# A change to a kernel

A Trainium2 kernel in Tile for eight cores. Each change is traced through the code before it is run; then its result is given, and at the end why.

## The reference

~~~python
import numpy as np
import jax
import jax.numpy as jnp
def _softmax(x, axis=-1):
    return jax.nn.softmax(x, axis=axis)
def _gelu(x):
    return jax.nn.gelu(x, approximate=True)
def _silu(x):
    return jax.nn.silu(x)
def _sigmoid(x):
    return jax.nn.sigmoid(x)
def _layernorm(x, axis=-1, eps=1e-05):
    m = jnp.mean(x, axis=axis, keepdims=True)
    v = jnp.var(x, axis=axis, keepdims=True)
    return (x - m) / jnp.sqrt(v + eps)
def _scatter_add(tgt, idx, src, axis=0):
    return tgt.at[idx].add(src)
def _segment_sum(src, seg, n):
    return jax.ops.segment_sum(src, seg, n)
kernel_name = 'mk_xattn_ffn_d1_seqx_r8_ecbbb5'
def setup_float32(seed: int=0):
    np.random.seed(seed)
    _w = jnp.asarray
    def _rec_inputs():
        import jax
        import jax.numpy as jnp
        _rk = jax.random.key(0)
        x = -0.000125 + 0.9999 * jax.random.normal(jax.random.fold_in(_rk, 1), (64, 128, 128), jnp.float32)
        _lenS = 128 - jax.random.randint(jax.random.fold_in(_rk, 7), (64,), 0, max(1, 128 // 4) + 1, jnp.int32)
        _lenS2 = 77 - jax.random.randint(jax.random.fold_in(_rk, 8), (64,), 0, max(1, 77 // 4) + 1, jnp.int32)
        _ctx_768P = jax.random.normal(jax.random.fold_in(_rk, 11), (64, 16, 96), jnp.float32)
        _ctx_768c = jax.random.dirichlet(jax.random.fold_in(_rk, 511), 0.3 * jnp.ones((16,), jnp.float32), (64, 77))
        _ctx_768t = jnp.einsum('bsk,bkd->bsd', _ctx_768c, _ctx_768P)
        _ctx_768t = _ctx_768t * jax.lax.rsqrt(jnp.mean(jnp.square(_ctx_768t)) + 1e-12) * 0.953939
        ctx_768 = 0.00272024 + 0.999456 * (_ctx_768t + 0.3 * jax.random.normal(jax.random.fold_in(_rk, 611), (64, 77, 96), jnp.float32))
        return (x, ctx_768)
    x, ctx_768 = _rec_inputs()
    def _L0_xattn_setup():
        import jax, jax.numpy as jnp
        import numpy as np
        HEADS = 16
        DIM_HEAD = 64
        SCALE = DIM_HEAD ** (-0.5)
        QUERY_DIM = 128
        CONTEXT_DIM = 96
        INNER_DIM = HEADS * DIM_HEAD
        key = jax.random.key(0)
        ks = jax.random.split(key, 7)
        B, Nq, Nk = (8, 512, 77)
        x = jax.random.normal(ks[0], (B, Nq, QUERY_DIM), dtype=jnp.float32)
        context = jax.random.normal(ks[1], (B, Nk, CONTEXT_DIM), dtype=jnp.float32)
        Wq = jax.random.normal(ks[2], (QUERY_DIM, INNER_DIM), dtype=jnp.float32) * QUERY_DIM ** (-0.5)
        Wk = jax.random.normal(ks[3], (CONTEXT_DIM, INNER_DIM), dtype=jnp.float32) * CONTEXT_DIM ** (-0.5)
        Wv = jax.random.normal(ks[4], (CONTEXT_DIM, INNER_DIM), dtype=jnp.float32) * CONTEXT_DIM ** (-0.5)
        Wo = jax.random.normal(ks[5], (INNER_DIM, QUERY_DIM), dtype=jnp.float32) * INNER_DIM ** (-0.5)
        bo = jnp.zeros((QUERY_DIM,), dtype=jnp.float32)
        return {'x': x, 'context': context, 'Wq': Wq, 'Wk': Wk, 'Wv': Wv, 'Wo': Wo, 'bo': bo}
    _L0_xattn_all = _L0_xattn_setup()
    _L0_xattn_in = {k: v for k, v in _L0_xattn_all.items() if k in ('Wq', 'Wk', 'Wv', 'Wo', 'bo')}
    del _L0_xattn_all
    def _L0_ffn_setup():
        import jax, jax.numpy as jnp
        import numpy as np
        HIDDEN = 128
        INNER = 512
        def _weight_quant(w):
            scale = 1.0 / jnp.clip(jnp.mean(jnp.abs(w)), 1e-05)
            wq = jnp.clip(jnp.round(w * scale), -1.0, 1.0) / scale
            return w + jax.lax.stop_gradient(wq - w)
        def _act_quant(x):
            scale = 127.0 / jnp.clip(jnp.max(jnp.abs(x), axis=-1, keepdims=True), 1e-05)
            xq = jnp.clip(jnp.round(x * scale), -128.0, 127.0) / scale
            return x + jax.lax.stop_gradient(xq - x)
        def _bitlinear(x, w):
            return jnp.einsum('bsi,oi->bso', _act_quant(x), _weight_quant(w))
        key = jax.random.key(0)
        k0, k1, k2, k3 = jax.random.split(key, 4)
        x = jax.random.normal(k0, (4, 256, HIDDEN), dtype=jnp.float32)
        w_gate = jax.random.normal(k1, (INNER, HIDDEN), dtype=jnp.float32) / np.sqrt(HIDDEN)
        w_up = jax.random.normal(k2, (INNER, HIDDEN), dtype=jnp.float32) / np.sqrt(HIDDEN)
        w_down = jax.random.normal(k3, (HIDDEN, INNER), dtype=jnp.float32) / np.sqrt(INNER)
        return {'x': x, 'w_gate': w_gate, 'w_up': w_up, 'w_down': w_down}
    _L0_ffn_all = _L0_ffn_setup()
    _L0_ffn_in = {k: v for k, v in _L0_ffn_all.items() if k in ('w_gate', 'w_up', 'w_down')}
    del _L0_ffn_all
    return {'x': x, 'ctx_768': ctx_768, 'L0_xattn_Wq': _L0_xattn_in['Wq'], 'L0_xattn_Wk': _L0_xattn_in['Wk'], 'L0_xattn_Wv': _L0_xattn_in['Wv'], 'L0_xattn_Wo': _L0_xattn_in['Wo'], 'L0_xattn_bo': _L0_xattn_in['bo'], 'L0_ffn_w_gate': _L0_ffn_in['w_gate'], 'L0_ffn_w_up': _L0_ffn_in['w_up'], 'L0_ffn_w_down': _L0_ffn_in['w_down']}
def reference_float32(x, ctx_768, L0_xattn_Wq, L0_xattn_Wk, L0_xattn_Wv, L0_xattn_Wo, L0_xattn_bo, L0_ffn_w_gate, L0_ffn_w_up, L0_ffn_w_down):
    import jax
    import jax.numpy as jnp
    def _L0_xattn_ref(x, context, Wq, Wk, Wv, Wo, bo):
        import jax, jax.numpy as jnp
        import numpy as np
        HEADS = 16
        DIM_HEAD = 64
        SCALE = DIM_HEAD ** (-0.5)
        QUERY_DIM = 128
        CONTEXT_DIM = 96
        INNER_DIM = HEADS * DIM_HEAD
        B, Nq, _ = x.shape
        Nk = context.shape[1]
        q = x @ Wq
        k = context @ Wk
        v = context @ Wv
        q = q.reshape(B, Nq, HEADS, DIM_HEAD).transpose(0, 2, 1, 3)
        k = k.reshape(B, Nk, HEADS, DIM_HEAD).transpose(0, 2, 1, 3)
        v = v.reshape(B, Nk, HEADS, DIM_HEAD).transpose(0, 2, 1, 3)
        sim = jnp.einsum('bhid,bhjd->bhij', q, k) * SCALE
        attn = jax.nn.softmax(sim, axis=-1)
        out = jnp.einsum('bhij,bhjd->bhid', attn, v)
        out = out.transpose(0, 2, 1, 3).reshape(B, Nq, INNER_DIM)
        return out @ Wo + bo
    def _L0_ffn_ref(x, w_gate, w_up, w_down):
        import jax, jax.numpy as jnp
        import numpy as np
        HIDDEN = 128
        INNER = 512
        def _weight_quant(w):
            scale = 1.0 / jnp.clip(jnp.mean(jnp.abs(w)), 1e-05)
            wq = jnp.clip(jnp.round(w * scale), -1.0, 1.0) / scale
            return w + jax.lax.stop_gradient(wq - w)
        def _act_quant(x):
            scale = 127.0 / jnp.clip(jnp.max(jnp.abs(x), axis=-1, keepdims=True), 1e-05)
            xq = jnp.clip(jnp.round(x * scale), -128.0, 127.0) / scale
            return x + jax.lax.stop_gradient(xq - x)
        def _bitlinear(x, w):
            return jnp.einsum('bsi,oi->bso', _act_quant(x), _weight_quant(w))
        gate = jax.nn.silu(_bitlinear(x, w_gate))
        up = _bitlinear(x, w_up)
        return _bitlinear(gate * up, w_down)
    x = x + _L0_xattn_ref(_layernorm(x, axis=-1), ctx_768, L0_xattn_Wq, L0_xattn_Wk, L0_xattn_Wv, L0_xattn_Wo, L0_xattn_bo)
    x = x + _L0_ffn_ref(_layernorm(x, axis=-1), L0_ffn_w_gate, L0_ffn_w_up, L0_ffn_w_down)
    return x
_drawn_inputs = setup_float32
def setup_float32(seed=0):
    import zlib
    import numpy as np
    out = dict(_drawn_inputs(seed))
    spreads = {'L0_xattn_bo': (0.0, 0.1)}
    factors = {}
    for name, (base, spread) in spreads.items():
        noise = np.random.default_rng([zlib.crc32(name.encode()), seed]).standard_normal(out[name].shape)
        drawn = base * np.exp(spread * noise) if base else spread * noise
        out[name] = jnp.asarray(drawn.astype(out[name].dtype))
    for name, factor in factors.items():
        out[name] = (out[name] * factor).astype(out[name].dtype)
    return out
def setup_inputs():
    return {k: jnp.asarray(v).astype(jnp.bfloat16) for k, v in setup_float32(0).items()}
def reference(**inputs):
    out = reference_float32(**{k: v.astype(jnp.float32) for k, v in inputs.items()})
    return jax.tree.map(lambda v: v.astype(jnp.bfloat16), out)
~~~

## The kernel

This version passes the check below.

~~~python
import concourse.bass as bass
import concourse.replica_groups as rg
from concourse import mybir
from concourse.masks import make_identity
BF = mybir.dt.bfloat16
F16 = mybir.dt.float16
F32 = mybir.dt.float32
I32 = mybir.dt.int32
ALU = mybir.AluOpType
ACTF = mybir.ActivationFunctionType
AX = mybir.AxisListType
ET = mybir.EngineType
ALL = ("core_a", "core_b", "hbm")
G = 4
NK = 77
LIMIT = 1e25
RND = 1536.0
def input_shard_spec():
    return {"x": (ALL, None, None), "ctx_768": (ALL, None, None)}
def peer(arm, logical):
    node = arm.node_id_4
    dst = rg.logical_to_physical_core_id(logical % 128, node)
    a = rg.CoreAddress.from_physical(dst)
    return a.pnc, a.rid, rg.get_dma_mask_from_physical(arm.pa.phys, dst)
def arrivals(arm):
    base, node = arm.logical - arm.logical % 8, arm.node_id_4
    me = rg.logical_to_physical_core_id(base % 128, node)
    return sum(
        rg.get_dma_mask_from_physical(rg.logical_to_physical_core_id((base + r) % 128, node), me).bit_count()
        for r in range(1, 8)
    )
def kernel(tc, ins, outs):
    nc = tc.nc
    out = outs[0]
    V, A, P, T, S = nc.vector, nc.scalar, nc.gpsimd, nc.tensor, nc.sync
    from contextlib import ExitStack
    with ExitStack() as es:
        cst = es.enter_context(tc.sbuf_pool(name="cst", bufs=1))
        wk = es.enter_context(tc.sbuf_pool(name="wk", bufs=3))
        ps = es.enter_context(tc.psum_pool(name="ps", bufs=2))
        recv = [cst.tile([128, 7, 256], BF, name=f"recv{g}") for g in range(G)]
        x_sb = cst.tile([128, G, 2, 128], BF, name="x_sb")
        ctx_sb = cst.tile([128, 5, 96], BF, name="ctx_sb")
        wq_sb = cst.tile([128, 1024], BF, name="wq_sb")
        wk_sb = cst.tile([128, 1024], BF, name="wk_sb")
        wv_sb = cst.tile([128, 1024], BF, name="wv_sb")
        wo_sb = cst.tile([128, 8, 128], BF, name="wo_sb")
        bo_sb = cst.tile([128, 128], BF, name="bo_sb")
        wf_sb = cst.tile([128, 3, 512], BF, name="wf_sb")
        x_v = ins["x"].rearrange("(g b) t d -> g (b t) d", g=G).rearrange("g (p j) d -> p g j d", j=2)
        c_v = ins["ctx_768"].rearrange("b k c -> (b k) c")
        S.dma_start(out=x_sb[:, 0:1], in_=x_v[:, 0:1])
        A.dma_start(out=ctx_sb[:, 0:4], in_=c_v[0:512].rearrange("(c p) d -> p c d", p=128))
        A.dma_start(out=ctx_sb[0:104, 4], in_=c_v[512:616])
        S.dma_start(out=wk_sb[0:96], in_=ins["L0_xattn_Wk"][:, :])
        S.dma_start(out=x_sb[:, 1:G], in_=x_v[:, 1:G])
        S.dma_start(out=wq_sb[:], in_=ins["L0_xattn_Wq"][:, :])
        A.dma_start(out=wv_sb[0:96], in_=ins["L0_xattn_Wv"][:, :])
        S.dma_start(out=wo_sb[:], in_=ins["L0_xattn_Wo"].rearrange("(c p) o -> p c o", p=128))
        S.dma_start(out=bo_sb[:], in_=ins["L0_xattn_bo"].rearrange("(o d) -> o d", o=1).to_broadcast([128, 128]))
        S.dma_start(out=wf_sb[:, 0], in_=ins["L0_ffn_w_gate"].rearrange("(p c) d -> p (c d)", c=4))
        S.dma_start(out=wf_sb[:, 1], in_=ins["L0_ffn_w_up"].rearrange("(p c) d -> p (c d)", c=4))
        S.dma_start(out=wf_sb[:, 2], in_=ins["L0_ffn_w_down"][:, :])
        idb = cst.tile([128, 128], BF, name="idb")
        make_identity(nc, idb[:])
        idh = cst.tile([128, 128], F16, name="idh")
        one0 = cst.tile([128, 128], BF, name="one0")
        V.memset(one0[:], 1.0)
        onef = cst.tile([128, 128], F32, name="onef")
        P.memset(onef[:], 1.0)
        avg = cst.tile([128, 128], BF, name="avg")
        V.memset(avg[:], 1.0 / 128)
        mhalf = cst.tile([128, G, 2], F32, name="mhalf")
        V.memset(mhalf[:], -0.5)
        wake = cst.tile([128, 1], F32, name="wake")
        A.activation(wake[:], one0[:, 0:1], ACTF.Exp)
        xnT = cst.tile([128, G, 256], BF, name="xnT")
        ctxT = cst.tile([128, 616], BF, name="ctxT")
        V.memset(wk_sb[96:128], 0.0)
        V.memset(wv_sb[96:128], 0.0)
        V.memset(ctxT[96:128], 0.0)
        QT = cst.tile([128, G, 8, 256], BF, name="QT")
        KT = cst.tile([128, G, 8, 154], BF, name="KT")
        VV = cst.tile([128, 8, 16, 66], BF, name="VV")
        V.memset(VV[64:128, 0:2], 0.0)
        ptb = [cst.tile([128, 2, 4, 128], BF, name=f"ptb{i}") for i in range(3)]
        V.memset(ptb[0][64:128], 0.0)
        P.memset(ptb[1][64:128], 0.0)
        P.memset(VV[0:NK, 0:2, :, 64:65], 1.0)
        P.tensor_copy(idh[:], idb[:])
        den = cst.tile([128, 8, 2, 2, 4], F32, name="den")
        x1 = cst.tile([128, G, 2, 128], F32, name="x1")
        wgu = cst.tile([128, 2, 512], BF, name="wgu")
        wd = cst.tile([128, 4, 128], BF, name="wd")
        xo = cst.tile([128, G, 256], BF, name="xo")
        ot = cst.tile([128, G, 8, 2, 2, 64], BF, name="ot")
        mv1 = cst.tile([128, G, 2, 2], F32, name="mv1")
        rs1 = cst.tile([128, G, 2], F32, name="rs1")
        nb1 = cst.tile([128, G, 2], F32, name="nb1")
        def evac(eng, dst, src):
            if eng is A:
                A.copy(dst, src)
            else:
                V.tensor_copy(dst, src)
        def stats(dst, src, nm):
            st = wk.tile([128, 2, 6], F32, name=f"st_{nm}", tag="st")
            for j in range(2):
                V.bn_stats(st[:, j], src[:, j])
            for j in range(2):
                V.bn_aggr(dst[:, j], st[:, j])
        st1 = cst.tile([128, G, 2, 6], F32, name="st1")
        def ln1_stats(g):
            for j in range(2):
                V.bn_stats(st1[:, g, j], x_sb[:, g, j])
            for j in range(2):
                V.bn_aggr(mv1[:, g, j], st1[:, g, j])
        def ln1_rstd(gs):
            V.tensor_scalar(rs1[:, gs], mv1[:, gs, :, 1], 1e-5, None, ALU.add)
            P.tensor_tensor(rs1[:, gs], rs1[:, gs], mhalf[:, gs], ALU.pow)
        def ln1_shift(gs):
            V.scalar_tensor_tensor(nb1[:, gs], mv1[:, gs, :, 0], -1.0, rs1[:, gs], ALU.mult, ALU.mult)
        xns = {}
        def ln1_apply(g, eng):
            xn = wk.tile([128, 2, 128], BF, name=f"xn{g}", tag="xn")
            for j in range(2):
                eng.tensor_scalar(xn[:, j], x_sb[:, g, j], rs1[:, g, j:j + 1], nb1[:, g, j:j + 1], ALU.mult, ALU.add)
            xns[g] = xn
        def ln1_t(g):
            xn = xns.pop(g)
            pt = ps.tile([128, 2, 128], BF, name=f"xt{g}", tag="sm", bufs=3)
            for j in range(2):
                T.transpose(pt[:, j], xn[:, j], idb[:])
            V.tensor_copy(xnT[:, g], pt[:].rearrange("p j t -> p (j t)"))
        def ctx_t():
            pt = ps.tile([96, 616], BF, name="ctxT_ps", tag="sm", bufs=3)
            for c in range(5):
                n = 128 if c < 4 else 104
                T.transpose(pt[:, c * 128:c * 128 + n], ctx_sb[0:n, c], idb[0:n, 0:n])
            A.copy(ctxT[0:96], pt[:])
        def qt(g, c, eng):
            pq = ps.tile([128, 2, 256], F32, name=f"q{g}{c}", tag="sm", bufs=3)
            for i in range(2):
                T.matmul(pq[:, i], wq_sb[:, bass.ts(2 * c + i, 128)], xnT[:, g], start=True, stop=True)
            evac(eng, QT[:, g, 2 * c:2 * c + 2], pq[:])
        def kt(g, c, eng):
            n = 3 if c < 2 else 2
            pk = ps.tile([128, 3, 154], F32, name=f"k{g}{c}", tag="sm", bufs=3)
            for i in range(n):
                T.matmul(pk[:, i], wk_sb[:, bass.ts(3 * c + i, 128)], ctxT[:, g * 154:(g + 1) * 154], start=True, stop=True)
            evac(eng, KT[:, g, 3 * c:3 * c + n], pk[:, 0:n])
        def vv(b, i, eng):
            pv = ps.tile([NK, 512], F32, name=f"v{b}{i}", tag="sm", bufs=3)
            T.matmul(pv[:], ctxT[:, b * NK:(b + 1) * NK], wv_sb[:, bass.ts(i, 512)], start=True, stop=True)
            evac(eng, VV[0:NK, b, 8 * i:8 * i + 8, 0:64], pv[:].rearrange("k (h d) -> k h d", d=64))
        pts, ons, pTs = {}, {}, {}
        sps, oks = {}, {}
        def scores(n):
            b, c = divmod(n, 2)
            g, hb = divmod(b, 2)
            sp = [ps.tile([NK, 4, 128], F32, name=f"s{n}{s}", tag="s", bufs=3) for s in range(2)]
            for i in range(4):
                for s in range(2):
                    pr = 4 * c + i
                    rows = slice(64 * s, 64 * s + 64)
                    T.matmul(
                        sp[s][:, i].rearrange("k (j p) -> k j p", j=2),
                        KT[rows, g, pr, hb * NK:(hb + 1) * NK],
                        QT[rows, g, pr].rearrange("d (j h p) -> d j h p", j=2, h=2)[:, :, hb],
                        start=True, stop=True,
                    )
            sps[n] = sp
        def expo(n, s):
            A.activation(ptb[n % 3][0:NK, s], sps[n][s][:], ACTF.Exp, scale=0.125)
        def heads_mm(n, s):
            b, c = divmod(n, 2)
            pt = ptb[n % 3]
            o = ps.tile([128, 4, 65], F32, name=f"o{n}{s}", tag="o", bufs=2)
            for i in range(4):
                T.matmul(o[:, i], pt[:, s, i], VV[:, b, 2 * (4 * c + i) + s, 0:65], start=True, stop=True)
            V.reciprocal(den[:, b, c, s], o[:, :, 64])
            oks[n, s] = o
        def heads_norm(n, s, eng=V):
            b, c = divmod(n, 2)
            o = oks.pop((n, s))
            if c == 0 and s == 0:
                ons[b] = wk.tile([128, 2, 4, 2, 64], BF, name=f"on{b}", tag="on")
            if eng is A:
                for i in range(4):
                    A.mul(ons[b][:, c, i, s], o[:, i, 0:64], den[:, b, c, s, i:i + 1])
            else:
                src = o[:, :, 0:64]
                if eng is P:
                    raw = wk.tile([128, 4, 64], F32, name=f"raw{n}{s}", tag="raw")
                    A.copy(raw[:], src)
                    src = raw[:]
                eng.tensor_tensor(
                    ons[b][:, c, :, s], src,
                    den[:, b, c, s].unsqueeze(2).to_broadcast([128, 4, 64]), ALU.mult,
                )
            if c == 1 and s == 1:
                g, hb = divmod(b, 2)
                ob = ons.pop(b)
                for j in range(2):
                    S.dma_start_transpose(
                        out=ot[:, g, :, j, hb],
                        in_=ob[64 * j:64 * j + 64].rearrange("p c i s d -> p (c i s d)"),
                    )
        xb = cst.tile([128, 2, 2, 128], F32, name="xb")
        def bias(g):
            for j in range(2):
                P.tensor_tensor(xb[:, g, j], x_sb[:, g, j], bo_sb[:], ALU.add)
        ys = {}
        def wo_mm(g, j):
            if j == 0:
                ys[g] = ps.tile([128, 2, 128], F32, name=f"y{g}", tag="sm", bufs=3)
            if g >= 2:
                T.matmul(ys[g][:, j], idb[:], x_sb[:, g, j], start=True, stop=False)
                T.matmul(ys[g][:, j], avg[:], bo_sb[:], start=False, stop=False)
            for pr in range(8):
                T.matmul(ys[g][:, j], ot[:, g, pr, j].rearrange("p h t -> p (h t)"), wo_sb[:, pr], start=pr == 0 and g < 2, stop=pr == 7)
        def wo_add(g):
            if g < 2:
                V.tensor_tensor(x1[:, g], ys[g][:], xb[:, g], ALU.add)
            else:
                A.copy(x1[:, g], ys[g][:])
        asum = cst.tile([128, 3], F32, name="asum")
        wm = cst.tile([128, 4], F32, name="wm")
        wr = cst.tile([128, 3], F32, name="wr")
        wc = cst.tile([128, 4], F32, name="wc")
        t1s = []
        def ternary_sum(w):
            V.tensor_reduce(asum[:, w:w + 1], wf_sb[:, w], AX.X, ALU.add, apply_absolute_value=True)
        def ternary_mean():
            msum = ps.tile([128, 3], F32, name="msum", tag="sm", bufs=3)
            T.matmul(msum[:], onef[:], asum[:], start=True, stop=True)
            V.tensor_scalar(wm[:, 0:3], msum[:], 1.0 / 65536, 1e-5, ALU.mult, ALU.max)
        def ternary_mean2():
            V.reciprocal(wr[:], wm[:, 0:3])
            P.tensor_tensor(wm[:, 3:4], wm[:, 1:2], wm[:, 2:3], ALU.mult)
            P.tensor_scalar(wc[:, 0:4], wm[:, 0:4], 1.0 / 127, 0.0, ALU.mult, ALU.add)
            P.tensor_scalar(wc[:, 1:2], wr[:, 1:2], 1e-5, 0.0, ALU.mult, ALU.add)
            for w in range(3):
                t1 = wk.tile([128, 512], F16, name=f"t1{w}", tag="t1")
                P.tensor_scalar(t1[:], wf_sb[:, w], wr[:, w:w + 1], RND, ALU.mult, ALU.add)
                t1s.append(t1)
        def ternary_clip(w):
            V.tensor_scalar(t1s[w][:], t1s[w][:], RND + 1.0, RND - 1.0, ALU.min, ALU.max)
        def ternary_b(w):
            t1 = t1s[w]
            pw = ps.tile([128, 4, 128], F16, name=f"pw{w}", tag="sm", bufs=3)
            for c in range(4):
                src = t1[:, bass.ts(c, 128)] if w < 2 else t1[:].rearrange("o (p c) -> o c p", c=4)[:, c]
                T.transpose(pw[:, c], src, idh[:])
            dst = wgu[:, w] if w < 2 else wd[:].rearrange("p c o -> p (c o)")
            A.activation(dst, pw[:].rearrange("p c o -> p (c o)"), ACTF.Copy, bias=-RND)
        hqs, dhs = {}, {}
        mv2 = cst.tile([128, G, 2, 2], F32, name="mv2")
        st2 = cst.tile([128, G, 2, 6], F32, name="st2")
        rs2 = cst.tile([128, G, 2], F32, name="rs2")
        c2 = cst.tile([128, G, 2, 128], F32, name="c2")
        am2 = cst.tile([128, G, 2], F32, name="am2")
        ri2 = cst.tile([128, G, 2], F32, name="ri2")
        f2 = cst.tile([128, G, 2], F32, name="f2")
        dq2 = cst.tile([128, G, 3, 2], F32, name="dq2")
        q2 = cst.tile([128, 8, 128], F16, name="q2")
        qT2 = cst.tile([128, 8, 128], BF, name="qT2")
        sg2 = cst.tile([128, 3, 512], F32, name="sg2")
        h2 = cst.tile([128, 3, 512], F32, name="h2")
        ah2 = cst.tile([128, 8], F32, name="ah2")
        def ln2(g):
            def stat():
                for j in range(2):
                    V.bn_stats(st2[:, g, j], x1[:, g, j] if g < 2 else ys[g][:, j])
            def aggr():
                for j in range(2):
                    V.bn_aggr(mv2[:, g, j], st2[:, g, j])
            def eps():
                V.tensor_scalar(rs2[:, g], mv2[:, g, :, 1], 1e-5, None, ALU.add)
                for j in range(2):
                    P.tensor_scalar(c2[:, g, j], x1[:, g, j], -1.0, mv2[:, g, j, 0:1], ALU.mult, ALU.add)
                P.tensor_tensor(rs2[:, g], rs2[:, g], mhalf[:, g], ALU.pow)
            def amax():
                V.tensor_reduce(am2[:, g], c2[:, g], AX.X, ALU.max, apply_absolute_value=True)
            def scale():
                V.tensor_tensor(am2[:, g], am2[:, g], rs2[:, g], ALU.mult)
            def floor():
                V.tensor_scalar(am2[:, g], am2[:, g], 1e-5, None, ALU.max)
            def recip():
                V.reciprocal(ri2[:, g], am2[:, g])
            def factor():
                V.scalar_tensor_tensor(f2[:, g], ri2[:, g], -127.0, rs2[:, g], ALU.mult, ALU.mult)
                P.tensor_tensor(
                    dq2[:, g, 0:2], am2[:, g].unsqueeze(1).to_broadcast([128, 2, 2]),
                    wc[:, 0:4:3].unsqueeze(2).to_broadcast([128, 2, 2]), ALU.mult,
                )
                P.tensor_tensor(dq2[:, g, 2], ri2[:, g], wc[:, 1:2].to_broadcast([128, 2]), ALU.mult)
            return [stat, aggr, eps, amax, scale, floor, recip, factor]
        qTs, pus, sgs, hTs = {}, {}, {}, {}
        def quant_x(t):
            g, j = divmod(t, 2)
            P.tensor_scalar(q2[:, t], c2[:, g, j], f2[:, g, j:j + 1], RND, ALU.mult, ALU.add)
        def codes_t(t, eng=A):
            pq = ps.tile([128, 128], F16, name=f"pq{t}", tag="sm", bufs=3)
            T.transpose(pq[:], q2[:, t], idh[:])
            if eng is A:
                A.activation(qT2[:, t], pq[:], ACTF.Copy, bias=-RND)
            else:
                V.tensor_scalar(qT2[:, t], pq[:], -RND, None, ALU.add)
        def gate_up(t, again=False):
            g, j = divmod(t, 2)
            nm, tag, bufs = (f"{t}r", "sm", 3) if again else (f"{t}", "s", 3)
            pg = ps.tile([128, 512], F32, name=f"pg{nm}", tag=tag, bufs=bufs)
            T.matmul(pg[:], qT2[:, t], wgu[:, 0], start=True, stop=True)
            if t not in pus:
                pus[t] = ps.tile([128, 512], F32, name=f"pu{nm}", tag=tag, bufs=bufs)
            T.matmul(pus[t][:], qT2[:, t], wgu[:, 1], start=True, stop=True)
            A.activation(sg2[:, t % 3], pg[:], ACTF.Silu, scale=dq2[:, g, 0, j:j + 1])
        ths = {}
        def hid_mul(t):
            V.tensor_tensor(h2[:, t % 3], sg2[:, t % 3], pus.pop(t)[:], ALU.mult)
        def hid_max(t):
            V.tensor_reduce(ah2[:, t:t + 1], h2[:, t % 3], AX.X, ALU.max, apply_absolute_value=True)
        def hid_floor(t):
            g, j = divmod(t, 2)
            th = wk.tile([128, 1], F32, name=f"th{t}", tag="th")
            V.tensor_scalar(th[:], ah2[:, t:t + 1], 1.0 / 127, dq2[:, g, 2, j:j + 1], ALU.mult, ALU.max)
            ths[t] = th
        def hid_q(t, eng):
            g, j = divmod(t, 2)
            th = ths.pop(t)
            fh = wk.tile([128, 1], F32, name=f"fh{t}", tag="fh")
            V.reciprocal(fh[:], th[:])
            hq = wk.tile([128, 512], F16, name=f"hq{t}", tag="hq")
            eng.tensor_scalar(hq[:], h2[:, t % 3], fh[:], RND, ALU.mult, ALU.add)
            dh = wk.tile([128, 1], F32, name=f"dh{t}", tag="dh", bufs=4)
            P.tensor_tensor(dh[:], th[:], dq2[:, g, 1, j:j + 1], ALU.mult)
            hqs[t], dhs[t] = hq, dh
        def hidden_t(t):
            hq = hqs.pop(t)
            parts = 1 if t < 7 else 2
            hTs[t] = []
            for i in range(parts):
                n = 4 // parts
                ph = ps.tile([128, n, 128], F16, name=f"ph{t}{i}", tag="sm", bufs=3)
                for k in range(n):
                    T.transpose(ph[:, k], hq[:, bass.ts(i * n + k, 128)], idh[:])
                hT = wk.tile([128, n, 128], BF, name=f"hT{t}{i}", tag=f"hTs{parts}")
                if i == 0:
                    A.activation(hT[:], ph[:], ACTF.Copy, bias=-RND)
                else:
                    V.tensor_scalar(hT[:], ph[:], -RND, None, ALU.add)
                hTs[t] += [hT[:, k] for k in range(n)]
        pys = {}
        def down(t):
            hT = hTs.pop(t)
            py = ps.tile([128, 128], F32, name=f"py{t}", tag="o", bufs=2)
            for k in range(4):
                T.matmul(py[:], hT[k], wd[:, k], start=k == 0, stop=k == 3)
            pys[t] = py
        def result(t):
            g, j = divmod(t, 2)
            if t < 6:
                yo = wk.tile([128, 128], F32, name=f"yo{t}", tag="yo")
                A.mul(yo[:], pys.pop(t)[:], dhs.pop(t)[:])
                P.tensor_tensor(xo[:, g, bass.ts(j, 128)], yo[:], x1[:, g, j], ALU.add)
            else:
                V.scalar_tensor_tensor(xo[:, g, bass.ts(j, 128)], pys.pop(t)[:], dhs.pop(t)[:], x1[:, g, j], ALU.mult, ALU.add)
        gd = cst.tile([128, 4], F32, name="gd")
        gi = cst.tile([1, 1], I32, name="gi")
        def guard_part(i):
            part = den[:, 0:7] if i == 0 else den[:, 7:8]
            V.tensor_reduce(gd[:, i:i + 1], part, AX.XYZW, ALU.max)
            V.tensor_reduce(gd[:, 2 + i:3 + i], part, AX.XYZW, ALU.min)
        def guard_flags():
            V.tensor_scalar(gd[:, 0:2], gd[:, 0:2], LIMIT, None, ALU.is_le)
            V.tensor_scalar(gd[:, 2:4], gd[:, 2:4], 1.0 / LIMIT, None, ALU.is_ge)
        def guard_sum():
            pg = ps.tile([1, 1], F32, name="guard", tag="o", bufs=2)
            for i in range(4):
                T.matmul(pg[:], onef[:, 0:1], gd[:, i:i + 1], start=i == 0, stop=i == 3)
            return pg
        def guard_load():
            return nc.values_load(gi[:], engines=[ET.PE, ET.Activation, ET.DVE, ET.Pool, ET.SP], min_val=0, max_val=512)
        def safe_heads():
            with tc.For_i(0, G) as g:
                with tc.For_i(0, 8) as pr:
                    qz = wk.tile([128, 256], BF, name="qz", tag="qz")
                    V.tensor_copy(qz[:], QT[:, bass.ds(g, 1), bass.ds(pr, 1)].rearrange("d a b t -> d (a b t)"))
                    kz = wk.tile([128, 2, 154], BF, name="kz", tag="kz")
                    V.memset(kz[:], 0.0)
                    for s in range(2):
                        rows = slice(64 * s, 64 * s + 64)
                        V.tensor_copy(kz[rows, s], KT[rows, bass.ds(g, 1), bass.ds(pr, 1)].rearrange("d a b k -> d (a b k)"))
                    for j in range(2):
                        for hb in range(2):
                            nm = f"{j}{hb}"
                            pe = wk.tile([64, 2, NK], BF, name=f"gp{nm}", tag="gp")
                            mx = wk.tile([64, 3, 2], F32, name=f"gm{nm}", tag="gm")
                            for s in range(2):
                                sp = ps.tile([64, NK], F32, name=f"gs{nm}{s}", tag="sm", bufs=3)
                                T.matmul(sp[:], qz[:, 128 * j + 64 * hb:128 * j + 64 * hb + 64], kz[:, s, hb * NK:(hb + 1) * NK], start=True, stop=True)
                                V.tensor_reduce(mx[:, 0, s:s + 1], sp[:], AX.X, ALU.max)
                                V.tensor_scalar(mx[:, 0, s:s + 1], mx[:, 0, s:s + 1], -0.125, None, ALU.mult)
                                A.activation(pe[:, s], sp[:], ACTF.Exp, scale=0.125, bias=mx[:, 0, s:s + 1])
                            V.tensor_reduce(mx[:, 1], pe[:], AX.X, ALU.add)
                            V.reciprocal(mx[:, 2], mx[:, 1])
                            pq = ps.tile([NK, 2, 64], BF, name=f"gt{nm}", tag="sm", bufs=3)
                            for s in range(2):
                                T.transpose(pq[:, s], pe[:, s], idb[0:64, 0:64])
                            pt = wk.tile([NK, 2, 64], BF, name=f"gq{nm}", tag="gq")
                            V.tensor_copy(pt[:], pq[:])
                            o = ps.tile([64, 2, 64], F32, name=f"go{nm}", tag="o", bufs=2)
                            for s in range(2):
                                vh = VV[0:NK, bass.ds(2 * g + hb, 1), bass.ds(2 * pr + s, 1), 0:64].rearrange("k a b e -> k (a b e)")
                                T.matmul(o[:, s], pt[:, s], vh, start=True, stop=True)
                            on = wk.tile([64, 2, 64], BF, name=f"gn{nm}", tag="gn")
                            for s in range(2):
                                V.tensor_scalar(on[:, s], o[:, s], mx[:, 2, s:s + 1], None, ALU.mult)
                            po = ps.tile([128, 64], BF, name=f"gr{nm}", tag="sm", bufs=3)
                            T.transpose(po[:], on[:].rearrange("t s e -> t (s e)"), idb[0:64, 0:64])
                            V.tensor_copy(ot[:, bass.ds(g, 1), bass.ds(pr, 1), j, hb].rearrange("d a b t -> d (a b t)"), po[:])
        warm = ps.tile([128, 8, 128], BF, name="warm", tag="sm", bufs=3)
        for i in range(24):
            T.transpose(warm[:, i % 8], idb[:], idb[:])
        es.enter_context(tc.manual_schedule(engines={ET.PE, ET.Activation, ET.DVE, ET.Pool}))
        def spin(k):
            w = ps.tile([128, 128], BF, name="spin", tag="o", bufs=2)
            for _ in range(k):
                T.transpose(w[:], idb[:], idb[:])
        nop = lambda: None
        ln1_stats(0)
        ln1_rstd(slice(0, 1))
        ln1_stats(1)
        ctx_t()
        spin(7)
        kt(0, 0, A)
        kt(0, 1, A)
        kt(0, 2, A)
        spin(3)
        ln1_shift(slice(0, 1))
        ln1_apply(0, V)
        ln1_t(0)
        vv(0, 0, A)
        spin(3)
        ln1_stats(2)
        qt(0, 0, V)
        qt(0, 1, A)
        qt(0, 2, V)
        scores(0)
        expo(0, 0)
        qt(0, 3, A)
        expo(0, 1)
        ln1_stats(3)
        ln1_rstd(slice(1, G))
        vv(0, 1, V)
        ln1_shift(slice(1, G))
        ln1_apply(1, P)
        P.memset(ptb[2][64:128], 0.0)
        ln1_apply(2, P)
        ln1_apply(3, P)
        for b in range(2, 8):
            P.memset(VV[64:128, b], 0.0)
            P.memset(VV[0:NK, b, :, 64:65], 1.0)
            if b == 3:
                bias(1)
        units = [[] for n in range(16)]
        units[0] = [lambda: vv(1, 0, A), lambda: vv(1, 1, V)]
        for g in range(1, G):
            units[4 * g - 4] += [lambda g=g: (ln1_t(g), kt(g, 0, A))]
            units[4 * g - 3] += [lambda g=g: kt(g, 1, A), lambda g=g: qt(g, 0, V), lambda g=g: qt(g, 1, A)]
            units[4 * g - 2] += [lambda g=g: kt(g, 2, A), lambda g=g: qt(g, 2, V), lambda g=g: qt(g, 3, A)]
            units[4 * g - 1] += [lambda g=g: vv(2 * g, 0, A), lambda g=g: vv(2 * g, 1, V), nop]
            units[4 * g] += [lambda g=g: vv(2 * g + 1, 0, A), lambda g=g: vv(2 * g + 1, 1, V)]
        units[12] += [lambda: ternary_b(0)]
        units[13] += [nop, lambda: ternary_b(1), nop]
        units[14] += [nop, lambda: wo_mm(2, 0), lambda: wo_mm(2, 1)]
        units[15] += [nop, nop, nop]
        later = [(2, lambda: ternary_sum(0)), (3, lambda: ternary_sum(1)), (4, lambda: ternary_sum(2))]
        bias(0)
        for g in range(G - 1):
            if g < 2:
                later += [(4 * g + 6, lambda g=g: wo_mm(g, 0)), (4 * g + 6, lambda g=g: wo_mm(g, 1))]
                later += [(4 * g + 6, lambda g=g: wo_add(g))]
            if g == 0:
                later += [(6, ternary_mean), (6, ternary_mean2)]
            if g < 2:
                later += [(4 * g + 6, f) for f in ln2(g)]
            if g == 0:
                later += [(9, lambda w=w: ternary_clip(w)) for w in range(3)]
            if g == 1:
                later += [(12, lambda: quant_x(0)), (12, lambda: quant_x(1)), (13, lambda: quant_x(2)), (13, lambda: quant_x(3))]
        def slot(n):
            if later and later[0][0] <= n:
                later.pop(0)[1]()
        for n in range(15):
            u = units[n]
            scores(n + 1)
            expo(n + 1, 0)
            u[0]()
            heads_mm(n, 0)
            slot(n)
            expo(n + 1, 1)
            u[1]()
            heads_norm(n, 0)
            slot(n)
            heads_mm(n, 1)
            slot(n)
            u[2]()
            heads_norm(n, 1)
            slot(n)
        while later:
            slot(15)
        A.activation(wake[:], wake[:], ACTF.Silu)
        heads_mm(15, 0)
        codes_t(0, V)
        codes_t(1, V)
        heads_norm(15, 0)
        heads_mm(15, 1)
        wo_add(2)
        norm2 = ln2(2)
        norm2[0]()
        guard_part(1)
        gate_up(0)
        heads_norm(15, 1, P)
        norm2[1]()
        norm2[2]()
        guard_part(0)
        guard_flags()
        codes_t(2)
        codes_t(3)
        gate_up(1)
        pg = guard_sum()
        hid_mul(0)
        V.tensor_copy(gi[:], pg[:])
        ternary_b(2)
        hid_max(0)
        norm2[3]()
        norm2[4]()
        gate_up(2)
        hid_mul(1)
        norm2[5]()
        norm2[6]()
        norm2[7]()
        ok = guard_load()
        with tc.If(ok < 512, preferred_fallthrough_block=False):
            safe_heads()
            for g in range(G - 1):
                wo_mm(g, 0)
                wo_mm(g, 1)
                wo_add(g)
                for f in ln2(g):
                    f()
            for t in range(4):
                quant_x(t)
            for t in range(4):
                codes_t(t)
            for t in range(3):
                gate_up(t, True)
                if t < 2:
                    hid_mul(t)
                if t == 0:
                    hid_max(t)
        quant_x(4)
        quant_x(5)
        o_v = out.rearrange("(r g b) t d -> g r (b t) d", r=8, g=G).rearrange("g r (p j) d -> g p r (j d)", j=2)
        late = [lambda: wo_add(3)] + ln2(3) + [lambda: (quant_x(6), quant_x(7))]
        spots = {1: 4, 2: 5, 3: 1}
        def ffn_step(t):
            n = spots.get(t, 0)
            def step():
                nonlocal n
                if n > 0:
                    late.pop(0)()
                    n -= 1
            if 1 <= t < 6:
                gate_up(t + 2)
            if 1 <= t < 8:
                hid_max(t)
            step()
            if t == 0:
                step()
                step()
            if 1 <= t < 7:
                hid_mul(t + 1)
            step()
            if t < 8:
                hid_floor(t)
            step()
            if 3 <= t < 8:
                result(t - 3)
            if t < 8:
                hid_q(t, V if t == 7 else P)
            while n > 0:
                step()
            if 1 <= t < 9:
                hidden_t(t - 1)
            if t >= 2:
                down(t - 2)
            if t == 8:
                result(5)
            if t == 9:
                result(6)
                result(7)
            if t == 0:
                codes_t(4)
                wo_mm(3, 0)
                wo_mm(3, 1)
            if t == 1:
                codes_t(5)
            if t == 3:
                codes_t(6)
                codes_t(7)
        for t in range(2):
            ffn_step(t)
        with tc.collective(replica_groups=[list(range(8))], shared_outs=[r[:] for r in recv], sems=G) as cc:
            def send(g):
                for arm in tc.SwitchCoreId([ET.Pool, ET.SP]):
                    rank = arm.logical % 8
                    if rank == 0:
                        S.dma_start(out=o_v[g, :, 0], in_=xo[:, g])
                        cc.wait_entry_barrier(synchronizes=[recv[g][:]])
                        cc.wait_inc(cc.sems[g], arrivals(arm), acquire=[recv[g][:]])
                        S.dma_start(out=o_v[g, :, 1:8], in_=recv[g][:])
                    else:
                        pnc, rid, mask = peer(arm, arm.logical - rank)
                        cc.remote_dma(recv[g][:, rank - 1], xo[:, g], remote_sem=cc.sems[g],
                                      pid=pnc, routing_id=rid, dma_engine_mask=mask)
            for t in range(2, 10):
                ffn_step(t)
                if t >= 4 and t % 2 == 0:
                    send((t - 4) // 2)
            send(3)
~~~

## The check

Each version is built for the chip and then run in the instruction-level simulator with its race detector on. The run must end, and the outputs must be finite and agree with the reference within bounds. A version can fail by a data race, a semaphore race, a deadlock, NaN or inf, wrong values, a read of memory that it has not written, or a refusal by the build. The simulator fills memory that was never written with NaN and refuses most reads of bytes that still belong to an earlier tile. Tile gives a tile its slot at its first write; tiles of one tag take their slots in the order in which the code first writes them, while other ready work may be reordered; a deadlock over slots is found when the kernel is built.

## Change 1, to the kernel above

~~~diff
--- before.py
+++ after.py
@@ -188,16 +188,11 @@
                 for i in range(4):
                     A.mul(ons[b][:, c, i, s], o[:, i, 0:64], den[:, b, c, s, i:i + 1])
             else:
-                src = o[:, :, 0:64]
-                if eng is P:
-                    raw = wk.tile([128, 4, 64], F32, name=f"raw{n}{s}", tag="raw")
-                    A.copy(raw[:], src)
-                    src = raw[:]
                 eng.tensor_tensor(
-                    ons[b][:, c, :, s], src,
+                    ons[b][:, c, :, s], o[:, :, 0:64],
                     den[:, b, c, s].unsqueeze(2).to_broadcast([128, 4, 64]), ALU.mult,
                 )
-            if c == 1 and s == 1:
+            if c == 1 and s == 1 and b < 7:
                 g, hb = divmod(b, 2)
                 ob = ons.pop(b)
                 for j in range(2):
@@ -205,6 +200,11 @@
                         out=ot[:, g, :, j, hb],
                         in_=ob[64 * j:64 * j + 64].rearrange("p c i s d -> p (c i s d)"),
                     )
+        def last_t(c):
+            pt = ps.tile([128, 4, 128], BF, name=f"ot_ps{c}", tag="sm", bufs=3)
+            for i in range(4):
+                T.transpose(pt[:, i], ons[7][:, c, i].rearrange("p s d -> p (s d)"), idb[:])
+            A.copy(ot[:, 3, 4 * c:4 * c + 4, :, 1], pt[:].rearrange("p i (j t) -> p i j t", j=2))
         xb = cst.tile([128, 2, 2, 128], F32, name="xb")
         def bias(g):
             for j in range(2):
@@ -267,34 +267,42 @@
         sg2 = cst.tile([128, 3, 512], F32, name="sg2")
         h2 = cst.tile([128, 3, 512], F32, name="h2")
         ah2 = cst.tile([128, 8], F32, name="ah2")
-        def ln2(g):
+        def ln2_stats(g):
             def stat():
                 for j in range(2):
-                    V.bn_stats(st2[:, g, j], x1[:, g, j] if g < 2 else ys[g][:, j])
+                    V.bn_stats(st2[:, g, j], x1[:, g, j])
             def aggr():
                 for j in range(2):
                     V.bn_aggr(mv2[:, g, j], st2[:, g, j])
-            def eps():
-                V.tensor_scalar(rs2[:, g], mv2[:, g, :, 1], 1e-5, None, ALU.add)
+            def centre():
                 for j in range(2):
                     P.tensor_scalar(c2[:, g, j], x1[:, g, j], -1.0, mv2[:, g, j, 0:1], ALU.mult, ALU.add)
-                P.tensor_tensor(rs2[:, g], rs2[:, g], mhalf[:, g], ALU.pow)
+            return [stat, aggr, centre]
+        def ln2_scales(g0, g1):
+            gs, n = slice(g0, g1), g1 - g0
+            def eps():
+                V.tensor_scalar(rs2[:, gs], mv2[:, gs, :, 1], 1e-5, None, ALU.add)
+                P.tensor_tensor(rs2[:, gs], rs2[:, gs], mhalf[:, gs], ALU.pow)
             def amax():
-                V.tensor_reduce(am2[:, g], c2[:, g], AX.X, ALU.max, apply_absolute_value=True)
+                V.tensor_reduce(am2[:, gs], c2[:, gs], AX.X, ALU.max, apply_absolute_value=True)
             def scale():
-                V.tensor_tensor(am2[:, g], am2[:, g], rs2[:, g], ALU.mult)
+                V.tensor_tensor(am2[:, gs], am2[:, gs], rs2[:, gs], ALU.mult)
             def floor():
-                V.tensor_scalar(am2[:, g], am2[:, g], 1e-5, None, ALU.max)
+                V.tensor_scalar(am2[:, gs], am2[:, gs], 1e-5, None, ALU.max)
             def recip():
-                V.reciprocal(ri2[:, g], am2[:, g])
+                V.reciprocal(ri2[:, gs], am2[:, gs])
             def factor():
-                V.scalar_tensor_tensor(f2[:, g], ri2[:, g], -127.0, rs2[:, g], ALU.mult, ALU.mult)
-                P.tensor_tensor(
-                    dq2[:, g, 0:2], am2[:, g].unsqueeze(1).to_broadcast([128, 2, 2]),
-                    wc[:, 0:4:3].unsqueeze(2).to_broadcast([128, 2, 2]), ALU.mult,
-                )
-                P.tensor_tensor(dq2[:, g, 2], ri2[:, g], wc[:, 1:2].to_broadcast([128, 2]), ALU.mult)
-            return [stat, aggr, eps, amax, scale, floor, recip, factor]
+                V.scalar_tensor_tensor(f2[:, gs], ri2[:, gs], -127.0, rs2[:, gs], ALU.mult, ALU.mult)
+                for g in range(g0, g1):
+                    P.tensor_tensor(
+                        dq2[:, g, 0:2], am2[:, g].unsqueeze(1).to_broadcast([128, 2, 2]),
+                        wc[:, 0:4:3].unsqueeze(2).to_broadcast([128, 2, 2]), ALU.mult,
+                    )
+                    P.tensor_tensor(dq2[:, g, 2], ri2[:, g], wc[:, 1:2].to_broadcast([128, 2]), ALU.mult)
+            return [eps, amax, scale, floor, recip, factor]
+        def ln2(g):
+            st, sc = ln2_stats(g), ln2_scales(g, g + 1)
+            return [*st, *sc]
         qTs, pus, sgs, hTs = {}, {}, {}, {}
         def quant_x(t):
             g, j = divmod(t, 2)
@@ -514,33 +522,26 @@
         heads_mm(15, 0)
         codes_t(0, V)
         codes_t(1, V)
+        wo_add(2)
+        heads_mm(15, 1)
+        gate_up(0)
         heads_norm(15, 0)
-        heads_mm(15, 1)
-        wo_add(2)
-        norm2 = ln2(2)
-        norm2[0]()
         guard_part(1)
-        gate_up(0)
-        heads_norm(15, 1, P)
-        norm2[1]()
-        norm2[2]()
+        heads_norm(15, 1)
         guard_part(0)
         guard_flags()
+        last_t(0)
         codes_t(2)
         codes_t(3)
         gate_up(1)
         pg = guard_sum()
         hid_mul(0)
         V.tensor_copy(gi[:], pg[:])
-        ternary_b(2)
         hid_max(0)
-        norm2[3]()
-        norm2[4]()
+        last_t(1)
         gate_up(2)
         hid_mul(1)
-        norm2[5]()
-        norm2[6]()
-        norm2[7]()
+        ternary_b(2)
         ok = guard_load()
         with tc.If(ok < 512, preferred_fallthrough_block=False):
             safe_heads()
@@ -548,7 +549,7 @@
                 wo_mm(g, 0)
                 wo_mm(g, 1)
                 wo_add(g)
-                for f in ln2(g):
+                for f in ln2(g) if g < 2 else []:
                     f()
             for t in range(4):
                 quant_x(t)
@@ -560,11 +561,9 @@
                     hid_mul(t)
                 if t == 0:
                     hid_max(t)
-        quant_x(4)
-        quant_x(5)
         o_v = out.rearrange("(r g b) t d -> g r (b t) d", r=8, g=G).rearrange("g r (p j) d -> g p r (j d)", j=2)
-        late = [lambda: wo_add(3)] + ln2(3) + [lambda: (quant_x(6), quant_x(7))]
-        spots = {1: 4, 2: 5, 3: 1}
+        late = ln2_stats(2) + ln2_stats(3) + ln2_scales(2, 4) + [lambda: [quant_x(t) for t in range(4, 8)]]
+        spots = {0: 3, 1: 7, 2: 3}
         def ffn_step(t):
             n = spots.get(t, 0)
             def step():
@@ -574,6 +573,10 @@
                     n -= 1
             if 1 <= t < 6:
                 gate_up(t + 2)
+            if t == 0:
+                wo_mm(3, 0)
+                wo_mm(3, 1)
+                wo_add(3)
             if 1 <= t < 8:
                 hid_max(t)
             step()
@@ -601,11 +604,9 @@
             if t == 9:
                 result(6)
                 result(7)
-            if t == 0:
+            if t == 1:
                 codes_t(4)
-                wo_mm(3, 0)
-                wo_mm(3, 1)
-            if t == 1:
+            if t == 2:
                 codes_t(5)
             if t == 3:
                 codes_t(6)
~~~

### Trace

1. Hunks in order.
 - `heads_norm`: the Pool path through `raw` is dropped. The SP transposes now run only for `b < 7`.
 - `last_t(c)` is new: four PE transposes of `ons[7][:, c, i]` into a PSUM tile of tag "sm", then `A.copy` into `ot[:, 3, 4c:4c+4, :, 1]`.
 - `ln2` is split into `ln2_stats` (3 callables) and `ln2_scales(g0, g1)` (6 callables).
 - The tail after n=14 is reordered. `norm2` is gone and `ternary_b(2)` comes later.
 - The `If` body skips `ln2(2)`.
 - The top-level `quant_x(4)` and `quant_x(5)` are removed. `late` and `spots` are rewritten.
 - `wo_mm(3, ·)` and `wo_add(3)` move to the head of step 0. `codes_t(4)` moves from t=0 to t=1, and `codes_t(5)` from t=1 to t=2.

2. Do shapes and layout hold in `last_t`? `ons[7]` is `[128, 2, 4, 2, 64]`, so `[:, c, i]` flattens to 128 columns `(s d)`. Its transpose has partition `(s d)` and column = token, which is 64·j + t. The copy splits columns as `(j t)` with j=2 into `ot[:, 3, 4c+i, j, 1, t]`. The SP version took `ob[64 * j:64 * j + 64]` with columns `(c i s d)`, which lands on the same place. The PSUM tile is BF like its input and takes 1024 B of a 2 KiB bank. The Trainium skill says a PE transpose writes the input dtype uncast, and pairs are aligned here (unit step, even runs). ScalarE may read PSUM at any dtype.

3. Is `ons[7]` complete before `last_t`? The c=0 half comes from `heads_norm(14, 0)` and `heads_norm(14, 1)` at n=14. The c=1 half comes from `heads_norm(15, 0)` and `heads_norm(15, 1)`, both written before `last_t(0)`. With `b < 7` the `ons.pop(b)` is skipped for b=7, so the Python name survives. No later tile of tag "on" is made.

4. Are the operands of `heads_norm(15, 1)` on V legal? There is one PSUM tensor input, `o[:, :, 0:64]`, and one SBUF input, `den`. VectorE may take one PSUM tensor input, so this is legal.

5. Do slots suffice for tag "o" (2)? `heads_mm(15, 0)` and `heads_mm(15, 1)` now both live before either norm. `o14,0` and `o14,1` are read for the last time in n=14, so two slots are free. The guard tile takes `o15,0`'s slot after `heads_norm(15, 0)`, which is earlier in the code. No cycle arises.

6. Tag "sm" (3): first writes run ys2, pq0, pq1, ot_ps0, pq2, pq3, ot_ps1, pw2. `ot_ps0` needs ys2's slot at the latest, and `wo_add(2)` stands before it. Every other tile is consumed right after it is written. Tag "s" (3): pg0, pu0, pg1, pu1, pg2, pu2. The slot of pu0 is needed by `gate_up(2)`, and `hid_mul(0)` stands before that. No deadlock over slots shows.

7. `guard_part(1)` reads `den[:, 7:8]`. Both reciprocals of n=15 are issued inside `heads_mm`, earlier in the code. `guard_part(0)` reads b=0..6, which is long finished.

8. Does the ninth callable in `ln2(0)` and `ln2(1)` push `later` too far? Four slots per n give:
 - n=6: wo_mm, wo_mm, wo_add, mean.
 - n=7: mean2, stat, aggr, centre.
 - n=8: eps, amax, scale, floor.
 - n=9: recip, factor, clip0, clip1.
 - n=10: clip2, wo_mm(1,0), wo_mm(1,1), wo_add(1).
 - n=11 and n=12: eight of the nine of `ln2(1)`.
 - n=13: factor, quant 0, 1, 2. n=14: quant 3.

 `ternary_b(0)` at n=12 follows clip0, and `codes_t(0)` to `codes_t(3)` come after n=14. All are in time.

9. `late` in numbers: `ln2_stats(2)` gives 3, `ln2_stats(3)` 3, `ln2_scales(2, 4)` 6, and the list of four `quant_x` calls is 1, so 13. `spots = {0: 3, 1: 7, 2: 3}` also sums to 13, so nothing is left over. The remaining question is where each item falls against its readers.

10. t=0: `wo_add(3)` writes `x1[:, 3]`. Three `step()` calls pop stat, aggr and centre of g=2. `x1[:, 2]` exists from `wo_add(2)`.

11. t=1, n=7: the first `step()` pops stat(3), the one after `hid_mul(2)` pops aggr(3), and the one after `hid_floor(1)` pops centre(3). `hid_q(1, P)` follows. `while n > 0: step()` then pops the remaining four: eps, amax, scale, floor. Ten of thirteen are spent. recip, factor and the quant item remain in `late`.

12. Still at t=1, `hidden_t(0)` runs, then `if t == 1: codes_t(4)`. That is `T.transpose(pq[:], q2[:, t], idh[:])` with t=4, reading `q2[:, 4]`. Who wrote those bytes? The writers of `q2` are the `quant_x` calls only. `later` covers t=0..3, the `If` body covers `for t in range(4)`, and the old top-level `quant_x(4)` is deleted. The fourth candidate is the last item of `late`, `[quant_x(t) for t in range(4, 8)]`.

13. t=2, n=3: the first `step()` pops recip, the second factor, and the third, after `hid_floor(2)`, the quant item. So `quant_x(4)` comes in the step after `codes_t(4)`. Could scheduling move it ahead? The kernel is under `manual_schedule` for PE, Activation, DVE and Pool. A write that the code places after a read of the same slice is a write-after-read dependence, so it must wait for that read. On every schedule the transpose reads `q2[:, 4]` before any write.

14. Consequence: `q2` is a `cst` tile with bufs=1 and no earlier owner, so the slice is never-written memory, which the simulator holds as NaN. Without a stop at the read, NaN would pass into `qT2[:, 4]`, then `gate_up(4)` at t=2, and on to the output rows of t=4.

15. The others: `codes_t(5)` at the end of t=2 follows the quant item, and `codes_t(6)` and `codes_t(7)` at t=3 also follow it. `gate_up(4)` at t=2 reads `dq2[:, 2]` in its Silu as the scale. `gate_up(t + 2)` is the first thing in the step, while factor is popped later in t=2, so `dq2[:, 2]` too is read before it is written. That is a second fault of the same kind.

16. Weighing: slots, operands, the layout of `last_t` and the `If` body show no fault. Two reads run ahead of their writers, `q2[:, 4]` at t=1 and `dq2[:, 2, 0]` at t=2, both on every schedule, and `q2[:, 4]` is met first. The forecast is a read of never-written memory; its visible form could also be called NaN.

Verdict before the run: it reads memory that it has not written, or goes out of bounds (chance of passing: 3 in 100).

### Result

The version produced NaN or inf.

~~~text
concourse.bass_interp.WorkerFailure: Worker process crashed during simulation: 1 (exit code 1), 2 (exit code 1), 3 (exit code 1), 4 (exit code 1), 5 (exit code 1), 6 (exit code 1), 7 (exit code 1), 8 (exit code 1)
Worker 1 raised bass_rust.NonfiniteError: pq4_1443 has 16384 nan elements, 100%
(The other workers' errors are in this exception's `raised`, and on stderr.)
~~~

## Trying a fix

Steps 12 and 13 found it: worker 1's `pq4_1443`, with 16384 = 128 × 128 NaN, is `codes_t(4)`'s PSUM tile. Moving the three `late` items left by `spots` to t=1 cures that and step 15's early `dq2[:, 2]` read.

~~~diff
--- before.py
+++ after.py
@@ -564,5 +564,5 @@
         o_v = out.rearrange("(r g b) t d -> g r (b t) d", r=8, g=G).rearrange("g r (p j) d -> g p r (j d)", j=2)
         late = ln2_stats(2) + ln2_stats(3) + ln2_scales(2, 4) + [lambda: [quant_x(t) for t in range(4, 8)]]
-        spots = {0: 3, 1: 7, 2: 3}
+        spots = {0: 3, 1: 10}
         def ffn_step(t):
             n = spots.get(t, 0)
~~~

The counts are 3 + 10 = 13, so all of `late` is spent. At t=1, three items go before `hid_q(1, P)` and seven in the `while` loop, so `quant_x(4)` precedes `codes_t(4)` and `factor` precedes `gate_up(4)`. No PSUM tile is added and the order of slots stays. The remaining risk is a fault elsewhere in the change, such as the last transposes or the guard's new order, which the NaN hid. Chance of passing: 88 in 100.

The patched version passed the check.

The run confirms that with all thirteen items of `late` popped by the end of step 1 the version passes, though it was not run on a chip. The patch cures the fault by order alone. It gives up the spreading over step 2: recip, factor and all four `quant_x` calls now stand before `hidden_t(0)`. `quant_x(6)` and `quant_x(7)`, first read in step 3, could be a later item of their own; no run tested that.

## Why change 1 failed

The rule, for straight code under Tile: a write placed after a read of the same bytes of a tile waits for that read and cannot feed it. `q2` is a bufs=1 `cst` tile that only `quant_x` writes. Before the change, the top-level `quant_x(4)` protected the read.

On a chip the harm is real by the printed code: the transpose takes whatever bytes SBUF holds, `qT2[:, 4]` is never redone, and `gate_up(4)` carries it to the output. Not run.

The trace in hindsight. Steps 12 and 13 decided it, and they hold on every schedule; so do the counts of step 11. Step 14 foresaw NaN flowing onward if the read was not stopped. The result was NaN in the transpose's output, so the read itself was not refused, which settles that doubt and the one in step 16. Step 15's second fault, `gate_up(4)` reading `dq2[:, 2]` before factor, is real by the code but not reported. The patched version does not have it: all of `late` is popped by the end of t=1, before `gate_up(4)` at t=2.

To carry over. When work is moved into a popped list with a per-step budget, count the pops up to each reader and check that the producing item comes out before the reader's place in the code, here `quant_x(4)` before `codes_t(4)` and factor before `gate_up(4)`.
